# A change to a kernel

A Trainium2 kernel in raw Bass. Each change is traced through the code before it is run; then its result is given, and at the end why.

## The inputs

The reference program's inputs, by name, type and shape:

~~~text
x: float32 [2, 768, 32, 32]
L0_conv_in_proj_w: float32 [3072, 768]
L0_conv_conv_w: float32 [1536, 1, 3, 3]
L0_conv_conv_b: float32 [1536]
L0_conv_x_proj_weight: float32 [80, 1536]
L0_conv_A_logs: float32 [6144, 16]
L0_conv_Ds: float32 [6144]
L0_conv_dt_projs_weight: float32 [4, 1536, 48]
L0_conv_dt_projs_bias: float32 [4, 1536]
L0_conv_ln_gamma: float32 [1536]
L0_conv_ln_beta: float32 [1536]
L0_conv_out_proj_w: float32 [768, 1536]
L1_conv_w_qkv: float32 [2304, 768]
L1_conv_w_proj: float32 [768, 768]
L1_conv_b_proj: float32 [768]
L2_conv_weights: float32 [9]
L2_conv_conv_w: float32 [768, 1, 7, 7]
L2_conv_m7to5: float32 [25, 25]
L2_conv_m5to3: float32 [9, 9]
L3_conv_w_qkv: float32 [2304, 768]
L3_conv_w_proj: float32 [768, 768]
~~~

## The kernel

This version passes the check below. Parts that the changes do not touch are left out, as marked.

~~~python
from contextlib import ExitStack
import numpy as np
import concourse.bass as bass
from concourse import mybir
F32 = mybir.dt.float32
BF16 = mybir.dt.bfloat16
ALU = mybir.AluOpType
ACT = mybir.ActivationFunctionType
AX = mybir.AxisListType
P = 128
NB = 2
C = 768
CT = C // P
H = W = 32
L = H * W
# ... lines 16 to 22 left out
NS = 16
# ... lines 24 to 30 left out
    def sb(self, name, shape, dt=F32):
        return self.ctx.enter_context(self.nc.sbuf_tensor(f"{self.tag}_{name}", shape, dt))
    def ps(self, name, shape, dt=F32):
# ... lines 34 to 36 left out
def group_norm(nc, sems, tag, src, dst, group_in, group_out, load=None):
# ... lines 38 to 53 left out
        block = ctx.enter_context(nc.Block())
        @block.sync
        def _(sp):
            sp.dma_start(gin[:], group_in).then_inc(loaded, 16)
            sp.dma_start(gout[:], group_out).then_inc(loaded, 16)
            if load is not None:
                for b in range(NB):
                    sp.dma_start(src[:, :, b, :], load[b].rearrange("(t p) l -> p t l", p=P)).then_inc(loaded, 16)
# ... lines 62 to 106 left out
        def _(s):
            s.wait_ge(scaled, 4)
            s.activation(rstd[:], dev[:], ACT.Sqrt).then_inc(rooted, 1)
        @block.tensor
        def _(pe):
            pe.wait_ge(loaded, 32 + (16 * NB if load is not None else 0))
            pe.wait_ge(stat, CT * NB * (NH + 1) + 3)
            for k in range(CT):
                mm = pe.matmul(ps_grp[0:GROUPS, 0:2 * NB], gin[:, k, :],
                               moments[:, k * NB:(k + 1) * NB, :].rearrange("p b s -> p (b s)"),
                               start=k == 0, stop=k == CT - 1)
            mm.then_inc(grouped, 1)
            pe.wait_ge(scaled, 9)
            for k in range(CT):
                mm = pe.matmul(ps_chan[:, k * 2 * NB:(k + 1) * 2 * NB], gout[:, k, :],
                               grp[:].rearrange("g b s -> g (b s)"), start=True, stop=True)
            mm.then_inc(spread, 1)
def scan_inputs(nc, sems, xn, w_in, w_xproj, taps, xc_dram, z_dram, xdbl_dram):
    with ExitStack() as ctx:
# ... lines 126 to 129 left out
        tap = a.sb("tap", [P, 2, 10])
        pad = a.sb("pad", [P, NB, H + 2, W + 2])
        acc = a.sb("acc", [P, NB, L])
# ... lines 133 to 136 left out
        ps = [a.ps(f"ps{i}", [P, L]) for i in range(2)]
# ... lines 138 to 141 left out
        projected, evacuated, tapped, conv_done, xc_ready, tile_done, zeroed, xd_ready, xd_stored = (
            sems(f"pin_{n}") for n in ("projected", "evacuated", "tapped", "conv_done", "xc_ready",
                                       "tile_done", "zeroed", "xd_ready", "xd_stored"))
        block = ctx.enter_context(nc.Block())
# ... lines 146 to 259 left out
def scan(nc, sems, ident_in, w_dt, params, xc_dram, xdbl_dram, y_dram):
    U = NK * NS
    RING = 8
# ... lines 263 to 274 left out
    with ExitStack() as ctx:
# ... lines 276 to 283 left out
        ident = a.sb("ident", [P, P])
# ... lines 285 to 302 left out
        block = ctx.enter_context(nc.Block())
# ... lines 304 to 306 left out
        def _(sp):
# ... lines 308 to 330 left out
            for b in range(NB):
# ... lines 332 to 351 left out
                if b + 1 < NB:
                    for n in range(NS):
                        last = U * (t + 1) + U - NS + n + 1
# ... lines 355 to 413 left out
        def _(act):
# ... lines 415 to 444 left out
            with act.Fori(0, NB * JT // 2) as pairs:
                for s in range(2):
                    for k in range(NK):
# ... lines 448 to 452 left out
                        for n in range(NS):
# ... lines 454 to 457 left out
                            act.activation(plain(dA[:, n % AHEAD]), order(pd[k % 2][:], k), ACT.Exp,
                                           scale=par[:, s, k * NS + n:k * NS + n + 1]).then_inc(exp_ready, 1)
# ... lines 460 to 464 left out
                            if k == 0 and n == 8:
                                act.wait_ge(p_used, pairs * (2 * U) + s * U + RING)
                                act.wait_ge(y_stored, pairs * 32 + 16 * s + 16)
                                act.activation(yt[:], ysum[(s + 1) % 2][:], ACT.Identity).then_inc(y_evac, 1)
# ... lines 469 to 472 left out
            act.wait_ge(p_used, U * NB * JT + RING)
            act.wait_ge(y_stored, 16 * NB * JT + 16)
            act.activation(yt[:], ysum[1][:], ACT.Identity).then_inc(y_evac, 1)
        @block.gpsimd
        def _(pool):
            with pool.Fori(0, NB) as b:
                with pool.Fori(0, JT // 2) as pair:
                    for s in range(2):
                        for k in range(NK):
                            for n in range(NS):
# ... lines 483 to 493 left out
                                pool.tensor_tensor(unit, plain(b_all[:, n, :]),
                                                   plain(dtu[:, k % 2]), ALU.mult).then_inc(g_ready, 1)
        @block.vector
        def _(v):
            def make_dtu(km, s):
                v.tensor_tensor(dtu[:, km % 2], pd[km % 2][:], xc[:, s], ALU.mult).then_inc(dtu_ready, 1)
            def make_d(s, count):
                v.tensor_reduce(d_sum[:], par[:, s, U + NK:U + 2 * NK], AX.X, ALU.add).then_inc(d_ready, 1)
                v.wait_ge(d_ready, count)
                v.tensor_scalar(d_diag[:], ident[:], d_sum[:], None, ALU.mult).then_inc(d_ready, 1)
            def recur(k, n, u):
# ... lines 505 to 507 left out
                if k >= 2:
                    x, y = dA[:, n % AHEAD, L - 1::-1], g[:, n % RING, L - 1::-1]
                v.tensor_tensor_scan(y, x, y, 0.0, ALU.mult, ALU.add).then_inc(scanned, 1)
            def times_c(k, n, u):
                v.wait_ge(scanned, u + 1 + AHEAD)
                unit = plain(g[:, n % RING])
                v.tensor_tensor(unit, unit, order(c_all[:, n, :], k), ALU.mult).then_inc(p_ready, 1)
            v.memset(wdt[:].rearrange("p k d -> p (k d)"), 0.0).then_inc(wiped, 1)
            v.memset(ysum[1][:], 0.0).then_inc(p_used, 1)
            v.sem_inc(scanned, AHEAD)
# ... lines 518 to 522 left out
            with v.Fori(0, NB) as b:
                with v.Fori(0, JT // 2) as pair:
                    pairs = b * (JT // 2) + pair
                    units = [(s, k, n) for s in range(2) for k in range(NK) for n in range(NS)]
                    for i, (s, k, n) in enumerate(units):
# ... lines 528 to 533 left out
                        if k == 2 and n == 5:
                            v.wait_ge(loaded[(s + 1) % 2], load_count(pairs, s, 1))
                            v.wait_ge(p_used, pairs * (2 * U) + s * U + 1 + RING)
# ... lines 537 to 542 left out
def plain_half(ps, h):
    return ps[:, h * HF:(h + 1) * HF].rearrange("p (a b) -> p a b", b=W)
def scan_out(nc, sems, xr, x_dram, y_dram, z_dram, w_out, ln_in):
    NC = NB * NH
    with ExitStack() as ctx:
# ... lines 548 to 561 left out
        (x_loaded, w_loaded, z_loaded, filled, meaned, centred, squared, vared, rooted, inverted, normed, affined,
         gated, projected, added) = (
             sems(f"out_{n}") for n in ("x_loaded", "w_loaded", "z_loaded", "filled", "meaned", "centred", "squared",
                                        "vared", "rooted", "inverted", "normed", "affined", "gated", "projected",
                                        "added"))
        y_loaded = [sems(f"out_y_loaded{i}") for i in range(2)]
        block = ctx.enter_context(nc.Block())
        @block.sync
        def _(sp):
# ... lines 571 to 583 left out
            for b in range(NB):
                sp.dma_start(xr[:, :, b, :], x_dram[b].rearrange("(t p) l -> p t l", p=P)).then_inc(x_loaded, 16)
# ... lines 586 to 593 left out
        def _(pe):
# ... lines 595 to 607 left out
            def project(c, first, end):
                for o in range(first, end):
                    n = CT * c + o
                    if n >= 2:
                        pe.wait_ge(added, n - 1)
# ... lines 613 to 617 left out
            pe.wait_ge(filled, 1)
# ... lines 619 to 630 left out
        def _(act):
            act.wait_ge(filled, 2)
            for c in range(NC):
# ... lines 634 to 645 left out
                for j in range(JT):
                    act.wait_ge(normed, JT * c + j + 1)
                    act.activation(y[:, c % 2, j], y[:, c % 2, j], ACT.Identity, scale=ln[:, j, 0:1],
                                   bias=ln[:, j, 1:2]).then_inc(affined, 1)
        @block.gpsimd
        def _(pool):
            for c in range(NC):
                pool.wait_ge(z_loaded, 16 * (c + 1))
                for j in range(JT):
                    pool.wait_ge(affined, JT * c + j + 1)
                    pool.tensor_tensor(y[:, c % 2, j], y[:, c % 2, j], z[:, j], ALU.mult).then_inc(gated, 1)
        @block.vector
        def _(v):
# ... lines 659 to 662 left out
            def norm(c):
# ... lines 664 to 666 left out
                v.scalar_tensor_tensor(out=step[:], in0=ps_var[:], scalar=eps[:, 0:1], in1=rstd[:], op0=ALU.add,
                                       op1=ALU.mult).then_inc(inverted, 1)
                v.wait_ge(inverted, 5 * c + 2)
                v.tensor_tensor(step[:], step[:], rstd[:], ALU.mult).then_inc(inverted, 1)
                v.wait_ge(inverted, 5 * c + 3)
                v.tensor_scalar(step[:], step[:], -0.5, 1.5, ALU.mult, ALU.add).then_inc(inverted, 1)
                v.wait_ge(inverted, 5 * c + 4)
                v.tensor_tensor(rstd[:], rstd[:], step[:], ALU.mult).then_inc(inverted, 1)
                v.wait_ge(inverted, 5 * c + 5)
                for j in range(JT):
                    v.tensor_tensor(y[:, c % 2, j], y[:, c % 2, j], rstd[:], ALU.mult).then_inc(normed, 1)
            def add(c, first, end):
                b, h = c // NH, c % NH
                for o in range(first, end):
                    n = CT * c + o
                    v.wait_ge(projected, n + 1)
                    part = xr[:, o, b, h * HF:(h + 1) * HF]
                    v.tensor_tensor(part, part, ps_out[n % 2][:], ALU.add).then_inc(added, 1)
            v.memset(mean_of[:], 1.0 / DI).then_inc(filled, 1)
            v.memset(eps[:], EPS).then_inc(filled, 1)
            centre(0)
            v.wait_ge(x_loaded, 16 * NB)
            for c in range(NC):
# ... lines 690 to 692 left out
                add(c, 0, 2)
                if c + 1 < NC:
                    centre(c + 1)
                add(c, 2, CT)
def attention_inputs(nc, sems, tag, xn, w_qk, qk_dram):
    QT = 2 * CT
    qk_tiles = qk_dram.rearrange("w (t p) b l -> (w t) b p l", p=P)
    with ExitStack() as ctx:
# ... lines 701 to 703 left out
        ps = [a.ps(f"ps{i}", [P, L]) for i in range(2)]
# ... lines 705 to 707 left out
        block = ctx.enter_context(nc.Block())
        @block.sync
        def _(sp):
            def store(j):
                for b in range(NB):
                    sp.wait_ge(evacuated, j * NB + b + 1 + 2)
                    sp.dma_start(qk_tiles[j, b], out[:, b]).then_inc(stored[b], 16)
            for b in range(NB):
                sp.sem_inc(stored[b], 16)
            for s in range(2):
                sp.dma_start(w[:, s], w_qk[s]).then_inc(w_loaded[s], 16)
            with sp.Fori(0, QT // 2 - 1) as pair:
                for s in range(2):
                    sp.wait_ge(projected, pair * 4 + 2 * s + 2)
                    sp.dma_start(w[:, s], w_qk[pair * 2 + (s + 2)]).then_inc(w_loaded[s], 16)
                    store(pair * 2 + s)
            for s in range(2):
                store(QT - 2 + s)
            for b in range(NB):
                sp.wait_ge(stored[b], 16 * (QT + 1))
        @block.tensor
        def _(pe):
            with pe.Fori(0, QT // 2) as pair:
                for s in range(2):
                    pe.wait_ge(w_loaded[s], pair * 16 + 16)
                    for b in range(NB):
                        pe.wait_ge(evacuated, pair * 4 + 2 * s + b + 1)
                        for h in range(NH):
                            for k in range(CT):
                                mm = pe.matmul(ps[b][:, h * HF:(h + 1) * HF], w[:, s, k],
                                               xn[:, k, b, h * HF:(h + 1) * HF], start=k == 0, stop=k == CT - 1)
                        mm.then_inc(projected, 1)
        @block.scalar
        def _(act):
            act.sem_inc(evacuated, 2)
            with act.Fori(0, QT // 2) as pair:
                for s in range(2):
                    for b in range(NB):
                        act.wait_ge(projected, pair * 4 + 2 * s + b + 1)
                        act.wait_ge(stored[b], pair * 32 + 16 * s + 16)
                        act.activation(out[:, b], ps[b][:], ACT.Identity).then_inc(evacuated, 1)
def attention_values(nc, sems, tag, xn, w_v, v_dram, hd):
    HV = C // 2
    TB = L // P
    with ExitStack() as ctx:
# ... lines 753 to 755 left out
        ps = [[a.ps(f"ps{i}{h}", [P, HF]) for h in range(2)] for i in range(2)]
        w_loaded, projected, evacuated = (sems(f"{tag}_{n}") for n in ("w_loaded", "projected", "evacuated"))
        stored = [sems(f"{tag}_stored{i}") for i in range(2)]
        block = ctx.enter_context(nc.Block())
        @block.sync
        def _(sp):
            sp.dma_start(w[:], w_v).then_inc(w_loaded, 16)
            for n in range(NB * TB):
                sp.wait_ge(evacuated, 2 * n + 2)
                sp.dma_start(v_dram.rearrange("(h b) p t d -> b t p h d", b=NB)[n // TB, n % TB],
                             out[:, n % 2].rearrange("p (h d) -> p h d", d=hd)).then_inc(stored[n % 2], 16)
            for i in range(2):
                sp.wait_ge(stored[i], 16 * NB * TB // 2)
        @block.tensor
        def _(pe):
            pe.wait_ge(w_loaded, 16)
            for n in range(NB * TB):
                if n >= 2:
                    pe.wait_ge(evacuated, 2 * (n - 1))
                b, t = n // TB, n % TB
                for h in range(2):
                    for k in range(CT):
                        mm = pe.matmul(ps[n % 2][h][:, 0:HV], xn[:, k, b, t * P:(t + 1) * P],
                                       w[:, k, h * HV:(h + 1) * HV], start=k == 0, stop=k == CT - 1)
                mm.then_inc(projected, 1)
        @block.scalar
        def _(act):
            for n in range(NB * TB):
                act.wait_ge(projected, n + 1)
                if n >= 2:
                    act.wait_ge(stored[n % 2], 16 * (n // 2))
                for h in range(2):
                    act.activation(out[:, n % 2, h * HV:(h + 1) * HV], ps[n % 2][h][:, 0:HV],
                                   ACT.Identity).then_inc(evacuated, 1)
def sign_inputs(nc, sems, tag, xn, w_qk, half_ones, qk_dram, coef):
# ... lines 791 to 793 left out
    with ExitStack() as ctx:
# ... lines 795 to 801 left out
        ps = [a.ps(f"ps{i}", [P, L]) for i in range(2)]
# ... lines 803 to 805 left out
        c_loaded, projected, summed, signed, totalled, copied = (
            sems(f"{tag}_{n}") for n in ("c_loaded", "projected", "summed", "signed", "totalled", "copied"))
        block = ctx.enter_context(nc.Block())
        @block.sync
        def _(sp):
# ... lines 811 to 814 left out
            for b in range(NB):
                sp.sem_inc(stored[b], 16)
# ... lines 817 to 819 left out
            with sp.Fori(0, QT // 2 - 1) as pair:
# ... lines 821 to 829 left out
        def _(pe):
            with pe.Fori(0, QT // 2) as pair:
                for s in range(2):
                    pe.wait_ge(w_loaded[s], pair * 16 + 16)
                    for b in range(NB):
                        pe.wait_ge(signed, pair * 4 + 2 * s + b + 1)
                        for h in range(NH):
                            for k in range(CT):
                                mm = pe.matmul(ps[b][:, h * HF:(h + 1) * HF], w[:, s, k],
                                               xn[:, k, b, h * HF:(h + 1) * HF], start=k == 0, stop=k == CT - 1)
                        mm.then_inc(projected, 1)
            pe.wait_ge(c_loaded, 16)
            pe.wait_ge(summed, QT * NB + 2)
            for i in range(2):
                mm = pe.matmul(ps_sum[:, i * QT * NB:(i + 1) * QT * NB], halves[:, i], asum[:], start=True, stop=True)
            mm.then_inc(totalled, 1)
        @block.scalar
        def _(act):
            act.sem_inc(summed, 2)
            with act.Fori(0, QT // 2) as pair:
                for s in range(2):
                    for b in range(NB):
                        n = pair * 4 + (2 * s + b)
                        act.wait_ge(projected, n + 1)
                        act.wait_ge(summed, n + 2)
                        act.activation(junk[:], ps[b][:], ACT.Abs,
                                       accum_out=asum[:, bass.ds(n, 1)]).then_inc(summed, 1)
        @block.vector
        def _(v):
            v.sem_inc(signed, 2)
            with v.Fori(0, QT // 2) as pair:
                for s in range(2):
                    for b in range(NB):
                        n = pair * 4 + (2 * s + b)
                        v.wait_ge(summed, n + 3)
                        v.wait_ge(stored[b], pair * 32 + 16 * s + 16)
                        v.tensor_scalar(out[:, b], ps[b][:], 0.0, 0.5, ALU.is_ge, ALU.subtract).then_inc(signed, 1)
            v.wait_ge(totalled, 1)
            v.tensor_copy(tot[:].rearrange("p i n -> p (i n)"), ps_sum[:, 0:2 * QT * NB]).then_inc(copied, 1)
            v.wait_ge(copied, 1)
            const = 4.0 * HD ** -0.5 / float(HD * L) ** 2
            for i in range(2):
                v.scalar_tensor_tensor(out=coef[:].rearrange("p (t i b) -> p i t b", b=NB, i=2)[:, i],
                                       in0=tot[:, i, 0:CT * NB].rearrange("p (t b) -> p t b", b=NB), scalar=const,
                                       in1=tot[:, i, CT * NB:QT * NB].rearrange("p (t b) -> p t b", b=NB),
                                       op0=ALU.mult, op1=ALU.mult)
def quantised_values(nc, sems, tag, xn, w_v, ident_in, v_dram, scale_dram):
# ... lines 877 to 880 left out
    with ExitStack() as ctx:
# ... lines 882 to 888 left out
        ident = a.sb("ident", [P, P])
# ... lines 890 to 892 left out
        ps = [a.ps(f"ps{i}", [P, L]) for i in range(2)]
# ... lines 894 to 900 left out
        block = ctx.enter_context(nc.Block())
        @block.sync
        def _(sp):
# ... lines 904 to 912 left out
            for b in range(NB):
                sp.sem_inc(stored[b], 64)
            sp.dma_start(ident[:], ident_in).then_inc(c_loaded, 16)
            for s in range(2):
                sp.dma_start(w[:, s], w_v[s]).then_inc(w_loaded[s], 16)
            with sp.Fori(0, CT // 2 - 1) as pair:
# ... lines 919 to 927 left out
        def _(pe):
            pe.wait_ge(id_ready, 1)
            with pe.Fori(0, CT // 2) as pair:
                for s in range(2):
                    pe.wait_ge(w_loaded[s], pair * 16 + 16)
                    for b in range(NB):
                        pe.wait_ge(copied, pair * 4 + 2 * s + b + 1)
                        for h in range(NH):
                            for k in range(CT):
                                mm = pe.matmul(ps[b][:, h * HF:(h + 1) * HF], w[:, s, k],
                                               xn[:, k, b, h * HF:(h + 1) * HF], start=k == 0, stop=k == CT - 1)
# ... lines 939 to 947 left out
        def _(act):
            act.sem_inc(copied, 2)
            act.sem_inc(turned_out, 2)
            with act.Fori(0, CT // 2) as pair:
                for s in range(2):
                    for b in range(NB):
                        n = pair * 4 + (2 * s + b)
                        act.wait_ge(projected, n + 1)
                        act.wait_ge(rounded, n + 1)
                        act.activation(mag[:, b], ps[b][:], ACT.Abs).then_inc(magged, 1)
                        act.activation(val[:, b], ps[b][:], ACT.Identity).then_inc(copied, 1)
                    for b in range(NB):
                        n = pair * 4 + (2 * s + b)
                        act.wait_ge(turned_in, n + 1)
                        act.wait_ge(stored[b], pair * 128 + 64 * s + 64)
                        act.activation(turned[:, b], ps_t[b][:], ACT.Identity).then_inc(turned_out, 1)
        @block.vector
        def _(v):
            v.wait_ge(c_loaded, 16)
            v.tensor_copy(ident16[:], ident[:]).then_inc(id_ready, 1)
            v.sem_inc(rounded, 2)
            with v.Fori(0, CT // 2) as pair:
                for s in range(2):
                    for b in range(NB):
# ... lines 972 to 976 left out
                        v.tensor_scalar(top[:, b, 1:2], top[:, b, 0:1], 1e-6, None, ALU.add).then_inc(small, 1)
# ... lines 978 to 980 left out
                        v.tensor_scalar(top[:, b, 3:4], top[:, b, 2:3], 127.0, None, ALU.mult).then_inc(small, 1)
# ... lines 982 to 984 left out
                        v.tensor_scalar(big[:, b], val[:, b], top[:, b, 3:4], ROUND, ALU.mult, ALU.add) \
# ... lines 986 to 989 left out
                        v.tensor_scalar(top[:, b, 1:2], top[:, b, 3:4], 1e-6, 255.0, ALU.add, ALU.mult) \
# ... lines 991 to 993 left out
def attention(nc, sems, tag, heads, hd, ident_in, qk_dram, v_dram, o_dram, coef=None, scale_dram=None):
# ... lines 995 to 1002 left out
    with ExitStack() as ctx:
# ... lines 1004 to 1011 left out
        ident = a.sb("ident", [P, P])
        scale = a.sb("scale", [P, 2])
# ... lines 1014 to 1022 left out
        (i_loaded, filled, scored, small, found, maxed, exped, invert, normed, t_ready, t_used, pv_done,
         o_ready, stored) = (
             sems(f"{tag}_{n}") for n in ("i_loaded", "filled", "scored", "small", "found", "maxed", "exped",
# ... lines 1026 to 1030 left out
        block = ctx.enter_context(nc.Block())
        @block.sync
        def _(sp):
# ... lines 1034 to 1047 left out
            sp.sem_inc(v_loaded[1], V_LOAD)
            sp.sem_inc(stored, 16)
            sp.dma_start(ident[:], ident_in).then_inc(i_loaded, 16)
            sp.wait_ge(filled, fills)
            load_qk(0, 0)
            with sp.Fori(0, heads - 1) as h:
# ... lines 1054 to 1062 left out
        def _(pe):
# ... lines 1064 to 1069 left out
            def turn_over(i, g):
                pe.wait_ge(normed, g + 1)
                pe.wait_ge(t_used, g + 1)
                for t in range(TB):
                    mm = pe.transpose(ps_t[:, t], prob[:, (i + 1) % 2, t * P:(t + 1) * P], ident[:])
# ... lines 1075 to 1087 left out
            pe.sem_inc(t_ready, 1)
            pe.wait_ge(i_loaded, 16)
            pe.wait_ge(filled, fills)
            pe.wait_ge(qk_loaded[0], QK_LOAD)
            score(0, 0, 0)
            with pe.Fori(0, N // 2) as pair:
# ... lines 1094 to 1108 left out
        def _(act):
            def exp(s, nb, g):
                act.wait_ge(maxed, g + 1)
                act.wait_ge(t_ready, g + 1)
                act.activation(prob[:, nb % 2], ps_s[nb % 2][:], ACT.Exp, scale=scale[:, s:s + 1],
                               bias=top[:, nb % 2, 1:2], accum_out=den[:, nb % 2, 0:1]).then_inc(exped, 1)
            def gather(i, g):
# ... lines 1116 to 1118 left out
                if quant:
                    act.activation(dst, ps_t[:], ACT.Identity, bias=neg_round[:, 0:1]).then_inc(t_used, 1)
                else:
                    act.activation(dst, ps_t[:], ACT.Identity).then_inc(t_used, 1)
            act.sem_inc(exped, 2)
            act.sem_inc(t_used, 1)
            act.wait_ge(filled, fills)
            with act.Fori(0, N // 2) as pair:
# ... lines 1127 to 1135 left out
        def _(v):
            def find_max(s, nb, g, n):
                if nb == 0:
                    v.wait_ge(exped, g + 1)
                    if quant:
                        v.tensor_copy(scale[:, s:s + 1], coef[:, bass.ds(n, 1)]).then_inc(small, 1)
                    else:
                        v.memset(scale[:, s:s + 1], float(hd) ** -0.5).then_inc(small, 1)
# ... lines 1144 to 1148 left out
                v.tensor_scalar(top[:, nb % 2, 1:2], top[:, nb % 2, 0:1], scale[:, s:s + 1], -1.0, ALU.mult,
                                ALU.mult).then_inc(maxed, 1)
            def normalise(i, g):
# ... lines 1152 to 1154 left out
                if quant:
                    v.tensor_scalar(den[:, slot, 2:3], den[:, slot, 0:1], 1.0 / 255.0, None,
                                    ALU.mult).then_inc(invert, 1)
# ... lines 1158 to 1161 left out
                if quant:
                    v.tensor_scalar(prob[:, slot], prob[:, slot], den[:, slot, 1:2], ROUND, ALU.mult,
                                    ALU.add).then_inc(normed, 1)
                else:
                    v.tensor_scalar(prob[:, slot], prob[:, slot], den[:, slot, 1:2], None,
                                    ALU.mult).then_inc(normed, 1)
            def take_out(s, n):
                v.wait_ge(pv_done, n + 1)
                v.wait_ge(stored, n * 16 + 16)
                if quant:
                    v.tensor_scalar(out[:], ps_o[0:hd, :], back[:, s:s + 1], None, ALU.mult).then_inc(o_ready, 1)
                else:
                    v.tensor_copy(out[:], ps_o[0:hd, :]).then_inc(o_ready, 1)
            v.memset(turned[:, 1].rearrange("p t l -> p (t l)"), 0.0).then_inc(filled, 1)
            v.memset(val[:, 1].rearrange("p t d -> p (t d)"), 0.0).then_inc(filled, 1)
            v.memset(back[:], 0.0).then_inc(filled, 1)
            v.memset(prob[:].rearrange("p s l -> p (s l)"), 0.0).then_inc(filled, 1)
            v.memset(den[:].rearrange("p s l -> p (s l)"), 1.0).then_inc(filled, 1)
            v.memset(ps_o[:], 0.0).then_inc(filled, 1)
            v.memset(neg_round[:], -ROUND).then_inc(filled, 1)
            if KR > hd:
                v.memset(q[hd:KR].rearrange("p s l -> p (s l)"), 0.0).then_inc(filled, 1)
                v.memset(k[hd:KR].rearrange("p s l -> p (s l)"), 0.0).then_inc(filled, 1)
            v.wait_ge(filled, fills)
            v.sem_inc(pv_done, 1)
            with v.Fori(0, N // 2) as pair:
# ... lines 1188 to 1197 left out
def attention_out(nc, sems, tag, xr, w_out, bias_in, o_dram, y_out=None):
    with ExitStack() as ctx:
# ... lines 1200 to 1203 left out
        ps = [a.ps(f"ps{i}", [P, HF]) for i in range(2)]
        w_loaded, projected, added, stored = (sems(f"{tag}_{n}") for n in ("w_loaded", "projected", "added", "stored"))
        o_loaded = [sems(f"{tag}_o_loaded{b}") for b in range(NB)]
        flat = xr[:].rearrange("p t b l -> p t (b l)")
        block = ctx.enter_context(nc.Block())
        loads = CT + (bias_in is not None)
        @block.sync
        def _(sp):
            if bias_in is not None:
                sp.dma_start(bias[:], bias_in).then_inc(w_loaded, 16)
            for b in range(NB):
                sp.dma_start(o[:, :, b * L:(b + 1) * L], o_dram[b, 1:].rearrange("h d l -> (h d) l")
                             .rearrange("(t p) l -> p t l", p=P)).then_inc(o_loaded[b], 16)
                if b == 0:
                    for i in range(CT):
                        sp.dma_start(w[:, i], w_out[i]).then_inc(w_loaded, 16)
            if y_out is not None:
                for q in range(NB * NH):
                    sp.wait_ge(added, CT * (q + 1) + 2)
                    b, h = q // NH, q % NH
                    sp.dma_start(y_out[b].rearrange("(t p) l -> p t l", p=P)[:, :, h * HF:(h + 1) * HF],
                                 xr[:, :, b, h * HF:(h + 1) * HF]).then_inc(stored, 16)
                sp.wait_ge(stored, 16 * NB * NH)
        @block.tensor
        def _(pe):
            pe.wait_ge(w_loaded, 16 * loads)
            for b in range(NB):
                pe.wait_ge(o_loaded[b], 16)
            with pe.Fori(0, NB * NH) as q:
                for i in range(CT):
                    pe.wait_ge(added, q * CT + i + 1)
                    for k in range(CT):
                        mm = pe.matmul(ps[i % 2][:], w[:, i, k], o[:, k, bass.ds(q * HF, HF)], start=k == 0,
                                       stop=k == CT - 1)
                    mm.then_inc(projected, 1)
        @block.vector
        def _(v):
            v.sem_inc(added, 2)
            v.wait_ge(w_loaded, 16 * loads)
            with v.Fori(0, NB * NH) as q:
                for i in range(CT):
                    v.wait_ge(projected, q * CT + i + 1)
                    part = flat[:, i, bass.ds(q * HF, HF)]
                    if bias_in is not None:
                        v.scalar_tensor_tensor(out=part, in0=ps[i % 2][:], scalar=bias[:, i:i + 1], in1=part,
                                               op0=ALU.add, op1=ALU.add).then_inc(added, 1)
                    else:
                        v.tensor_tensor(part, ps[i % 2][:], part, ALU.add).then_inc(added, 1)
KS = 7
TAPS = KS * KS
def mixed_filters(nc, sems, filt, f7, f7_t, m75, m53, mix_in, masks):
    with ExitStack() as ctx:
        a = Stage(nc, ctx, "filt")
        full = a.sb("full", [P, CT, TAPS])
        full_t = a.sb("full_t", [TAPS, C])
        to5 = a.sb("to5", [TAPS, 25])
# ... lines 1260 to 1270 left out
        block = ctx.enter_context(nc.Block())
# ... lines 1272 to 1274 left out
        def _(sp):
            sp.dma_start(full[:], f7).then_inc(loaded, 16)
            sp.dma_start(full_t[:], f7_t).then_inc(loaded, 16)
            sp.dma_start(mask[:], masks).then_inc(loaded, 16)
            sp.dma_start(mix[:], mix_in.rearrange("(o n) -> o n", o=1).partition_broadcast(P)
                         .rearrange("p o n -> p (o n)")).then_inc(loaded, 16)
            sp.dma_start(filt[:], f7).then_inc(loaded, 16)
            sp.wait_ge(cleared, 2)
            for i in range(5):
                at = (i + 1) * KS + 1
                sp.dma_start(to5[at:at + 5], m75[i * 5:i * 5 + 5]).then_inc(loaded, 16)
            for i in range(3):
                at = (i + 1) * 5 + 1
                sp.dma_start(to3[at:at + 3], m53[i * 3:i * 3 + 3]).then_inc(loaded, 16)
        @block.tensor
        def _(pe):
            pe.wait_ge(loaded, 16 * loads)
            for i in range(2):
                pe.matmul(ps_t[i][0:25, 0:HC], to5[:], full_t[:, i * HC:(i + 1) * HC], start=True,
                          stop=True).then_inc(made, 1)
            for t in range(CT):
                mm = pe.matmul(ps5[:, t * 25:(t + 1) * 25], full_t[:, t * P:(t + 1) * P], to5[:], start=True,
                               stop=True)
            mm.then_inc(made, 1)
            pe.wait_ge(kept, 2)
            for t in range(CT):
                mm = pe.matmul(ps3[:, t * 9:(t + 1) * 9], f5_t[:, t * P:(t + 1) * P], to3[:], start=True, stop=True)
            mm.then_inc(made, 1)
        @block.vector
        def _(v):
            v.memset(to5[:], 0.0).then_inc(cleared, 1)
            v.memset(to3[:], 0.0).then_inc(cleared, 1)
            v.wait_ge(made, 2)
            for i in range(2):
                v.tensor_copy(f5_t[:, i * HC:(i + 1) * HC], ps_t[i][0:25, 0:HC]).then_inc(kept, 1)
            v.wait_ge(made, 4)
            v.tensor_copy(f5[:].rearrange("p t n -> p (t n)"), ps5[:, 0:CT * 25]).then_inc(kept, 1)
            v.tensor_copy(f3[:].rearrange("p t n -> p (t n)"), ps3[:, 0:CT * 9]).then_inc(kept, 1)
            n = 0
            for z in range(3):
                v.tensor_scalar(alpha[:, :, z], mask[:, :, 0], mix[:, z:z + 1], None, ALU.mult).then_inc(mixed, 1)
            n += 3
            for c in range(1, 3):
                v.wait_ge(mixed, n)
                for z in range(3):
                    v.scalar_tensor_tensor(out=alpha[:, :, z], in0=mask[:, :, c], scalar=mix[:, c * 3 + z:c * 3 + z + 1],
                                           in1=alpha[:, :, z], op0=ALU.mult, op1=ALU.add).then_inc(mixed, 1)
                n += 3
            v.wait_ge(mixed, n)
            v.wait_ge(kept, 4)
            for size, src, z in ((7, full, 2), (5, f5, 1), (3, f3, 0)):
                off = (KS - size) // 2
                for t in range(CT):
                    grid = filt[:, t].rearrange("p (a b) -> p a b", a=KS)[:, off:off + size, off:off + size]
                    part = src[:, t].rearrange("p (a b) -> p a b", a=size)
                    if size == 7:
                        v.tensor_scalar(grid, part, alpha[:, t, z:z + 1], None, ALU.mult).then_inc(mixed, 1)
                    else:
                        v.scalar_tensor_tensor(out=grid, in0=part, scalar=alpha[:, t, z:z + 1], in1=grid,
                                               op0=ALU.mult, op1=ALU.add).then_inc(mixed, 1)
# ... lines 1335 to 1424 stand in the diff
    def sems(name):
        stage, rest = name.split("_", 1)
        name = stage.rstrip("0123456789") + "_" + rest
        if name not in made:
            made[name] = nc.semaphore(name).__enter__()
        return made[name]
    def clear(*stages):
        with nc.Block() as block:
            @block.sync
            def _(sp):
                for name, semaphore in made.items():
                    if name.split("_")[0] in stages:
                        sp.sem_clear(semaphore)
    def dram(name, shape, dt=F32):
        return nc.dram_tensor(name, shape, dt, kind="Internal").ap()
    TB = L // P
    xc_dram = dram("xc_dram", [NB, JT, P, L])
    z_dram = dram("z_dram", [NB, JT, P, L])
    xdbl_dram = dram("xdbl_dram", [XR, NB, L])
    y_dram = dram("y_dram", [NB * JT + 1, P, L])
    H1, H3 = 12, 8
    qk1 = dram("qk1", [2, C, NB, L], BF16)
    v1 = dram("v1", [H1 * NB, P, TB, C // H1], BF16)
    back1 = dram("back1", [H1 * NB, C // H1, 1])
    o1 = dram("o1", [NB, H1 + 1, C // H1, L])
    qk3 = dram("qk3", [2, C, NB, L])
    v3 = dram("v3", [H3 * NB, P, TB, C // H3])
    o3 = dram("o3", [NB, H3 + 1, C // H3, L])
    def normed(name):
        return nc.sbuf_tensor(name, [P, CT, NB, L], F32)
    with normed("xn0") as xn:
        group_norm(nc, sems, "gn0", xn, xn, gn_in, gn_out, load=x)
        scan_inputs(nc, sems, xn, w_in, w_xproj, taps, xc_dram, z_dram, xdbl_dram.rearrange("r b l -> r (b l)"))
    scan(nc, sems, ident, w_dt, params, xc_dram, xdbl_dram, y_dram)
    with nc.sbuf_tensor("xr", [P, CT, NB, L], F32) as xr, nc.sbuf_tensor("coef", [P, H1 * NB], F32) as coef, \
            nc.sbuf_tensor("filters", [P, CT, TAPS], F32) as filt:
        scan_out(nc, sems, xr, x, y_dram, z_dram, w_so, ln)
        with normed("xn1") as xn:
            clear("gn")
            group_norm(nc, sems, "gn1", xr, xn, gn_in, gn_out)
            sign_inputs(nc, sems, "in1", xn, w_qk1, halves, qk1, coef)
            quantised_values(nc, sems, "val1", xn, w_v1, ident, v1, back1)
        attention(nc, sems, "att1", H1, C // H1, ident, qk1, v1, o1, coef=coef, scale_dram=back1)
        attention_out(nc, sems, "proj1", xr, w_o1, bias1, o1)
        with normed("xn2") as xn:
            clear("gn")
            group_norm(nc, sems, "gn2", xr, xn, gn_in, gn_out)
            mixed_filters(nc, sems, filt, f7, f7_t, m75, m53, mix, masks)
            depthwise(nc, sems, xn, xr, filt, ident)
        with normed("xn3") as xn:
            clear("gn", "in", "val", "att", "proj")
            group_norm(nc, sems, "gn3", xr, xn, gn_in, gn_out)
            attention_inputs(nc, sems, "in3", xn, w_qk3, qk3)
            attention_values(nc, sems, "val3", xn, w_v3, v3, C // H3)
        attention(nc, sems, "att3", H3, C // H3, ident, qk3, v3, o3)
        attention_out(nc, sems, "proj3", xr, w_o3, None, o3, y_out=out)
def kernel(x, L0_conv_in_proj_w, L0_conv_conv_w, L0_conv_conv_b, L0_conv_x_proj_weight, L0_conv_A_logs, L0_conv_Ds,
# ... lines 1482 to 1501 left out
    f7 = arr(L2_conv_conv_w).reshape(C, TAPS)
    inputs = dict(
# ... lines 1504 to 1506 left out
        ident=np.eye(P, dtype=np.float32),
# ... lines 1508 to 1520 left out
        f7=f7.reshape(CT, P, TAPS).transpose(1, 0, 2),
# ... lines 1522 to 1540 left out
    return result.results[0]["out"].reshape(NB, C, H, W)
~~~

## The check

Each version is built for the chip and then run in the instruction-level simulator with its race detector on. The run must end, and the outputs must be finite and agree with the reference within bounds. A version can fail by a data race, a semaphore race, a deadlock, NaN or inf, wrong values, a read of memory that it has not written, or a refusal by the build. The simulator fills memory that was never written with NaN and refuses most reads of bytes that still belong to an earlier tile.

## Change 1, to the kernel above

~~~diff
--- before.py
+++ after.py
@@ -1335,90 +1335,128 @@
                 n += CT
                 v.wait_ge(mixed, n)
 def depthwise(nc, sems, xn, xr, filt, ident_in):
-    ON_PE = 21
+    ON_POOL = 12
+    ON_PE = 16
+    ON_DVE = TAPS - ON_POOL - ON_PE
+    RING = 3
     MARGIN = KS // 2
     PW = W + 2 * MARGIN
-    VT = TAPS - ON_PE
     with ExitStack() as ctx:
         a = Stage(nc, ctx, "dw")
         ident = a.sb("ident", [P, P])
         diag = a.sb("diag", [P, 2, ON_PE, P])
         pad = a.sb("pad", [P, NB, H + 2 * MARGIN, PW])
-        acc = a.sb("acc", [P, NB, L])
+        acc = a.sb("acc", [P, L])
+        product = a.sb("product", [P, RING, L])
         cur = a.sb("cur", [P, 2, TAPS])
         ps = [a.ps(f"ps{b}", [P, L]) for b in range(NB)]
-        i_loaded, filled, padded, cur_ready, diag_ready, summed, tapped, added = (
-            sems(f"dw_{n}") for n in ("i_loaded", "filled", "padded", "cur_ready", "diag_ready", "summed", "tapped",
-                                      "added"))
+        i_loaded, filled, padded, cur_ready, diag_ready, multiplied, pooled, summed, tapped, added = (
+            sems(f"dw_{n}") for n in ("i_loaded", "filled", "padded", "cur_ready", "diag_ready", "multiplied",
+                                      "pooled", "summed", "tapped", "added"))
         block = ctx.enter_context(nc.Block())
         def window(b, tap):
             return pad[:, b, tap // KS:tap // KS + H, tap % KS:tap % KS + W]
+        def rows(tile):
+            return tile.rearrange("p (h w) -> p h w", h=H)
+        def of_tile(x, t, b):
+            return x[:, bass.ds(t, 1), b, :].rearrange("p o l -> p (o l)")
         @block.sync
         def _(sp):
             sp.dma_start(ident[:], ident_in).then_inc(i_loaded, 16)
         @block.scalar
         def _(act):
+            def fill(t, b):
+                act.activation(pad[:, b, MARGIN:MARGIN + H, MARGIN:MARGIN + W],
+                               rows(of_tile(xn, t, b)), ACT.Identity).then_inc(padded, 1)
+            def diagonals(t, s):
+                act.wait_ge(cur_ready, t + 1)
+                for i in range(ON_PE):
+                    mk = act.activation(diag[:, s, i], ident[:], ACT.Identity,
+                                        scale=cur[:, s, ON_DVE + ON_POOL + i:ON_DVE + ON_POOL + i + 1])
+                mk.then_inc(diag_ready, 1)
+            def tile(t, s, last):
+                for b in range(NB):
+                    if not (last and b):
+                        act.wait_ge(added, t * NB + b + 1)
+                        fill(t + b, 1 - b)
+                    if b and not last:
+                        diagonals(t + 1, 1 - s)
+                    for i in range(ON_POOL):
+                        q = (t * NB + b) * ON_POOL + i
+                        act.wait_ge(pooled, q + 1)
+                        act.activation(rows(product[:, i % RING]), window(b, ON_DVE + i), ACT.Identity,
+                                       scale=cur[:, s, ON_DVE + i:ON_DVE + i + 1]).then_inc(multiplied, 1)
             act.wait_ge(i_loaded, 16)
             act.wait_ge(filled, 1)
-            act.sem_inc(diag_ready, 1)
-            with act.Fori(0, CT // 2) as pair:
-                for s in range(2):
-                    t = pair * 2 + s
-                    for b in range(NB):
-                        act.wait_ge(added, t * NB + b + 1)
-                        act.activation(pad[:, b, MARGIN:MARGIN + H, MARGIN:MARGIN + W],
-                                       xn[:, bass.ds(t, 1), b, :].rearrange("p o (h w) -> p (o h) w", h=H),
-                                       ACT.Identity).then_inc(padded, 1)
-                        if b == 0:
-                            act.wait_ge(cur_ready, t + 1)
-                            for i in range(ON_PE):
-                                mk = act.activation(diag[:, s, i], ident[:], ACT.Identity,
-                                                    scale=cur[:, s, VT + i:VT + i + 1])
-                            mk.then_inc(diag_ready, 1)
+            fill(0, 0)
+            diagonals(0, 0)
+            with act.Fori(0, CT // 2 - 1) as pair:
+                for s in range(2):
+                    tile(pair * 2 + s, s, False)
+            tile(CT - 2, 0, False)
+            tile(CT - 1, 1, True)
+        @block.gpsimd
+        def _(pool):
+            pool.sem_inc(pooled, RING)
+            with pool.Fori(0, CT) as t:
+                for b in range(NB):
+                    for i in range(ON_POOL):
+                        q = t * (NB * ON_POOL) + (b * ON_POOL + i)
+                        pool.wait_ge(multiplied, q + 1)
+                        pool.wait_ge(pooled, q + RING)
+                        res = of_tile(xr, t, b)
+                        pool.tensor_tensor(res, res, product[:, i % RING], ALU.add).then_inc(pooled, 1)
         @block.tensor
         def _(pe):
             with pe.Fori(0, CT // 2) as pair:
                 for s in range(2):
                     t = pair * 2 + s
-                    pe.wait_ge(diag_ready, t + 2)
+                    pe.wait_ge(diag_ready, t + 1)
                     for b in range(NB):
                         pe.wait_ge(padded, t * NB + b + 1)
-                        pe.wait_ge(added, t * NB + b + 1)
                         for h in range(NH):
                             half = ps[b][:, h * HF:(h + 1) * HF].rearrange("p (a b) -> p a b", b=W)
                             for i in range(ON_PE):
-                                mm = pe.matmul(half, diag[:, s, i], window(b, VT + i)[:, h * H // 2:(h + 1) * H // 2],
+                                mm = pe.matmul(half, diag[:, s, i],
+                                               window(b, ON_DVE + ON_POOL + i)[:, h * H // 2:(h + 1) * H // 2],
                                                start=i == 0, stop=i == ON_PE - 1)
                         mm.then_inc(summed, 1)
         @block.vector
         def _(v):
+            def current(t, s):
+                v.tensor_copy(cur[:, s], filt[:, bass.ds(t, 1), :].rearrange("p o n -> p (o n)")) \
+                    .then_inc(cur_ready, 1)
+            def tile(t, s, last):
+                v.wait_ge(cur_ready, t + 1)
+                for b in range(NB):
+                    m = t * NB + b
+                    v.wait_ge(padded, m + 1)
+                    base = m * (ON_DVE + 1)
+                    for i in range(ON_DVE):
+                        if i == 0:
+                            v.tensor_scalar(rows(acc[:]), window(b, 0), cur[:, s, 0:1], None,
+                                            ALU.mult).then_inc(tapped, 1)
+                            continue
+                        v.wait_ge(tapped, base + i)
+                        v.scalar_tensor_tensor(out=rows(acc[:]), in0=window(b, i), scalar=cur[:, s, i:i + 1],
+                                               in1=rows(acc[:]), op0=ALU.mult, op1=ALU.add).then_inc(tapped, 1)
+                        if b == 0 and i == 2 and not last:
+                            current(t + 1, 1 - s)
+                    v.wait_ge(tapped, base + ON_DVE)
+                    v.wait_ge(pooled, m * ON_POOL + (ON_POOL + RING))
+                    res = of_tile(xr, t, b)
+                    v.tensor_tensor(res, res, acc[:], ALU.add).then_inc(tapped, 1)
+                    v.wait_ge(tapped, base + ON_DVE + 1)
+                    v.wait_ge(summed, m + 1)
+                    v.tensor_tensor(res, res, ps[b][:], ALU.add).then_inc(added, 1)
             v.memset(pad[:].rearrange("p b h w -> p (b h w)"), 0.0).then_inc(filled, 1)
-            v.sem_inc(added, NB)
-            with v.Fori(0, CT // 2) as pair:
-                for s in range(2):
-                    t = pair * 2 + s
-                    v.wait_ge(added, t * NB + 2)
-                    v.wait_ge(diag_ready, t + 1)
-                    v.tensor_copy(cur[:, s], filt[:, bass.ds(t, 1), :].rearrange("p o n -> p (o n)")) \
-                        .then_inc(cur_ready, 1)
-                    v.wait_ge(cur_ready, t + 1)
-                    for b in range(NB):
-                        v.wait_ge(padded, t * NB + b + 1)
-                        out = acc[:, b].rearrange("p (h w) -> p h w", h=H)
-                        base = t * (NB * (VT + 1)) + b * (VT + 1)
-                        for i in range(VT):
-                            if i == 0:
-                                v.tensor_scalar(out, window(b, 0), cur[:, s, 0:1], None, ALU.mult).then_inc(tapped, 1)
-                                continue
-                            v.wait_ge(tapped, base + i)
-                            v.scalar_tensor_tensor(out=out, in0=window(b, i), scalar=cur[:, s, i:i + 1], in1=out,
-                                                   op0=ALU.mult, op1=ALU.add).then_inc(tapped, 1)
-                        v.wait_ge(tapped, base + VT)
-                        res = xr[:, bass.ds(t, 1), b, :].rearrange("p o l -> p (o l)")
-                        v.tensor_tensor(res, res, acc[:, b], ALU.add).then_inc(tapped, 1)
-                        v.wait_ge(tapped, base + VT + 1)
-                        v.wait_ge(summed, t * NB + b + 1)
-                        v.tensor_tensor(res, res, ps[b][:], ALU.add).then_inc(added, 1)
+            v.sem_inc(added, 1)
+            current(0, 0)
+            with v.Fori(0, CT // 2 - 1) as pair:
+                for s in range(2):
+                    tile(pair * 2 + s, s, False)
+            tile(CT - 2, 0, False)
+            tile(CT - 1, 1, True)
 def build(nc, x, gn_in, gn_out, ident, w_in, w_xproj, taps, w_dt, params, ln, w_so, halves, w_qk1, w_v1, w_o1, bias1,
           f7, f7_t, m75, m53, mix, masks, w_qk3, w_v3, w_o3, out):
     made = {}
~~~

### Trace

1. The diff, in its order.
- Constants: taps split into ON_DVE = 49 - 12 - 16 = 21, ON_POOL = 12, ON_PE = 16, with RING = 3.
- Tiles: `diag` shrinks to 16 matrices per slot, `acc` becomes [P, L], and `product` [P, 3, L] is new.
- Semaphores: `multiplied` and `pooled` are new.
- Helpers: `rows` and `of_tile` are new.
- ScalarE: `fill`, `diagonals` and `tile` run one image ahead and write `pad`, `diag` and `product`.
- GpSimd: a new block adds `product` into `xr`.
- TensorE: the wait on `added` goes, and `diag_ready` is waited at t + 1.
- VectorE: `current` is prefetched into the other `cur` slot; there is a wait on `pooled`; `added` is seeded with 1; the last two tiles are peeled.

2. Tap coverage. VectorE uses taps 0..20. ScalarE with GpSimd uses 21..32 (`ON_DVE + i`, i up to 11). TensorE uses 33..48. All 49 are used once, and the `cur` column matches the window tap in each case. The fill order is (0,0), (0,1), (1,0), (1,1) and so on to (5,1), so `padded` counts m + 1 for m = 2t + b.

3. Legality and space. GpSimd adds fp32 `xr` and `product`, both in SBUF, and touches no PSUM. The ScalarE products go from SBUF to SBUF with a [P,1] scale. Per partition, `diag` falls by 5 KiB, `acc` by 4 KiB, and `product` adds 12 KiB. The growth is 3 KiB beside two 48 KiB tiles, far from the limit.

4. Does the dropped TensorE wait expose `ps[b]`? The last reader of `ps[b]` before m is VectorE at m - 2.
- For (t,1), `padded` 2t+2 comes from a fill that waited on `added` 2t+1. With the seed of 1, that means m up to 2t-1 is finished.
- For (t,0), the fill waited on `added` 2(t-1)+2 = 2t, so m up to 2t-2 is finished.
- Both cover m - 2. At m = 0 and 1 there is no earlier reader in this stage.
The suspicion closes by way of `padded`.

5. Are `diag` and `cur` overwritten too soon? `diagonals(t + 1, 1 - s)` follows the wait for `added` 2t+2, so TensorE work of tile t-1 is over. `current(t + 1, 1 - s)` is issued in tile t after three taps. VectorE has by then waited for `pooled` and `summed` of m = 2t-1, so the ScalarE products and diagonals of tile t-1 have read that slot. First trip: cur_ready 1 comes from `current(0, 0)` and 2 from tile 0. Last tile: t = 5 needs 6, which tile 4 gives. This holds.

6. The product ring. The slot is i % 3, and 12 is a multiple of 3, so it equals q % 3. Slot reuse at q needs GpSimd's q-3 done, which is `pooled` = 3 + (q-3) + 1 = q+1, as waited. GpSimd waits for `multiplied` q+1 and `pooled` q+3, which orders each in-place add of `xr` after the previous one. For q = 0 that is 1 and 3; for q = 143, 144 and 146. VectorE waits for 12m + 15, which is every add of image m, before it touches that part of `xr`.

7. VectorE counts. Each image gives 21 + 1 increments of `tapped`, and `base` = 22m. Image 0 waits reach 22; image 11 has base 242 and ends at 264. The single `acc` is rewritten only after the wait for `base + ON_DVE + 1`, which covers its reading add. The `xr` chain from `acc` to `ps` is also waited for.

8. Progress. ScalarE at (0, b=0) needs `added` 1, which is seeded. VectorE image 0 needs `padded` 1, 12 products and `summed` 1, and none of these needs an image-1 step. ScalarE at b=1 then gets `added` 2. In the last tile, b=0 waits for 11 and b=1 skips the fill. Nothing waits in a cycle.

9. ScalarE is now also a reader of `pad`, which it writes itself. Is each product ordered after its fill? Startup issues `fill(0, 0)`, whose increment is `padded`, then `diagonals(0, 0)`. Tile 0 waits for `added` 1, issues `fill(0, 1)`, waits for `pooled` 1, and reads `window(b, ON_DVE + i)` of slot 0 for q = 0. ScalarE never waits on `padded`.
- `cur_ready` 1 comes from a VectorE copy that does not depend on the fill.
- `added` 1 is the plain `sem_inc(added, 1)`.
- `pooled` 1 is met by `sem_inc(pooled, RING)`, and so are the q = 1 and 2 waits (2 and 3).
So no wait reached by q = 0, 1 or 2 follows from completion of `fill(0, 0)`.

10. Could another chain cover later images? For m = 1, `fill(0, 1)` precedes the image-0 products, whose completion reaches ScalarE through `multiplied`, `pooled` and `added` 2. For m = 2, `fill(1, 0)` precedes the image-1 products, and `added` 3 follows them. The kernel itself signals only the last of several ScalarE instructions (`mk.then_inc`), so a later completion covers an earlier one. Later images are thus ordered. Only the first image's first three reads lack a chain.

11. Does a same-engine read after write need one? The Trainium skill's VectorE page reports a stale ScalarE accumulator output used as the next instruction's scale, and says the vendor's compiler treats same-engine read-after-write as needing a semaphore. In-order issue is therefore not enough by that rule. Seventeen activations lie between here, so a stale value on silicon is unlikely, but they give no semaphore edge. The kernel elsewhere pays for such edges on this engine: `act.wait_ge(summed, n + 2)` in `sign_inputs` waits for the previous ScalarE write of `junk`, with no other visible purpose. In the old depthwise code ScalarE never read `pad`, so this dependency is new.

12. Weighing. Tap values, counts, PSUM reuse, `cur`, `diag`, the ring and space all close. What stays open is `fill(0, 0)` against products 0, 1 and 2 of image 0, both on ScalarE with no wait between them. It is present on every schedule, because the only waits passed are met by seeds and an unrelated copy. The expected failure is a race report on `pad` at the first product; the doubt is whether the detector accepts queue order on this engine at that distance.

Verdict before the run: it fails with a data race (chance of passing: 27 in 100).

### Result

The version failed with a data race.

~~~text
RaceCondition: Single-core race (core 0)
READ(dw_pad) without proper synchronization with prior op WRITE(dw_pad) which is Activation instruction #2816, but this READ is only synchronized with Activation instructions through #2815.
Prior Instruction I-7895 : ACT Activation wait:S[dw_filled]>=1 out=[dt.float32@dw_pad_set+117:[[2888, 128], [38, 32], [1, 32]]] in=[dt.float32@xn2_set:[[12288, 128], [1, 1024]], 0, 1, 0] func=ActivationFunctionType.Identity  update:S[dw_padded]++1
Current Instruction I-7939 : ACT Activation wait:S[dw_pooled]>=R[Activation_tmp_7936] out=[dt.float32@dw_product_set:[[3072, 128], [1, 1024]]] in=[dt.float32@dw_pad_set+114:[[2888, 128], [38, 32], [1, 32]], 0, dt.float32@dw_cur_set+21:[[98, 128], [1, 1]], 0] func=ActivationFunctionType.Identity  update:S[dw_multiplied]++1
~~~

## Trying a fix

Step 9 found it: I-7895, Activation #2816, is `fill(0, 0)` writing `dw_pad` and raising `dw_padded`; I-7939 is a product activation reading slot 0 at column 21, ordered only through #2815. ScalarE needs `padded` 1 before its first product; step 10's chains cover later images.

~~~diff
--- before.py
+++ after.py
@@ -1391,4 +1391,5 @@
             fill(0, 0)
             diagonals(0, 0)
+            act.wait_ge(padded, 1)
             with act.Fori(0, CT // 2 - 1) as pair:
                 for s in range(2):
~~~

The wait orders products 0, 1 and 2 after `fill(0, 0)`. That fill is already issued, so no deadlock arises; `fill(0, 1)`, which raises `padded` to 2, comes after the wait, so the exact count 1 is safe. No count or space changes. Later images follow through `pooled`: product 12 waits for 13, which needs product 9, issued after `fill(0, 1)`. The remaining doubt is a second hidden race, in the ring or in `cur`, which recounting does not show. Chance of passing: 88 in 100.

The patched version passed the check.

The pass confirms that one completion wait on the first fill cures the fault, and that later images need no wait of their own; the patched version was not run on a chip. It gives up issuing `fill(0, 1)` and the first product before `fill(0, 0)` completes. The wait could also stand directly after `fill(0, 0)`, untested. In "reading slot 0 at column 21", 21 is the column of `cur`; the `pad` window starts at row 3, column 0.

## Why change 1 failed

The deciding rule is the message's: issue order between two activations on ScalarE does not count as synchronisation. The earlier passing depthwise had no such pair, because only TensorE and VectorE read `pad`, each after a `padded` wait.

On a chip, harm is unlikely. The skill calls ScalarE strict FIFO, and reports stale same-engine reads between consecutive instructions, removed on VectorE by one intervening op. Here 17 activations intervene. That exact ScalarE case was not run.

The trace in hindsight. The forecast before the first run was right. Steps 9 and 10 decided it. One detail of step 8 is wrong: ScalarE issues the image-0 products only after `fill(0, 1)`, which is an image-1 step. Its conclusion stands, since the wait before that fill, for `added` 1, is met by the seed. The message confirms the first of the three products named there; the second and third follow from the code and were not reported. The result settles the doubt in step 12: the checker does not accept queue order on ScalarE, even with 17 activations between. The patched version passed with a wait at startup alone, which bears out step 10 on the later images and shows no second fault hidden behind the first.

To carry over. When an engine starts to read a buffer that it also writes, check the first trips for a wait that depends on completion of that write; waits met by seeded increments or unrelated copies do not supply it.
